# A change to a kernel

A Trainium2 kernel in raw Bass. Each change is traced through the code before it is run; then its result is given, and at the end why.

## The inputs

From the reference program:

~~~python
kernel_name = 'mk_gnn_ffn_d1_gnn_r32_b0f516'
~~~

The reference program's inputs, by name, type and shape:

~~~text
x: float32 [3125, 256]
src: int32 [53125]
dst: int32 [53125]
L0_gnn_Wq: float32 [256, 256]
L0_gnn_bq: float32 [256]
L0_gnn_Wk: float32 [256, 256]
L0_gnn_bk: float32 [256]
L0_gnn_Wv: float32 [256, 256]
L0_gnn_bv: float32 [256]
L0_gnn_Wskip: float32 [256, 256]
L0_gnn_bskip: float32 [256]
L0_gnn_ln1_g: float32 [256]
L0_gnn_ln1_b: float32 [256]
L0_gnn_W1: float32 [256, 1024]
L0_gnn_b1: float32 [1024]
L0_gnn_W2: float32 [1024, 256]
L0_gnn_b2: float32 [256]
L0_gnn_ln2_g: float32 [256]
L0_gnn_ln2_b: float32 [256]
L0_ffn_Wr: float32 [256, 8]
L0_ffn_br: float32 [8]
L0_ffn_W1: float32 [8, 256, 256]
L0_ffn_b1: float32 [8, 256]
L0_ffn_g1: float32 [8, 256]
L0_ffn_be1: float32 [8, 256]
L0_ffn_m1: float32 [8, 256]
L0_ffn_v1: float32 [8, 256]
L0_ffn_W2: float32 [8, 256, 256]
L0_ffn_b2: float32 [8, 256]
L0_ffn_g2: float32 [8, 256]
L0_ffn_be2: float32 [8, 256]
L0_ffn_m2: float32 [8, 256]
L0_ffn_v2: float32 [8, 256]
L0_ffn_Wo: float32 [8, 256, 256]
L0_ffn_bo: float32 [8, 256]
~~~

## The kernel

This version passes the check below. Parts that the changes do not touch are left out, as marked.

~~~python
from contextlib import ExitStack
import concourse.bass as bass
from concourse import mybir
F32 = mybir.dt.float32
BF16 = mybir.dt.bfloat16
F32R = mybir.dt.float32r
I32 = mybir.dt.int32
ALU = mybir.AluOpType
ACT = mybir.ActivationFunctionType
AX = mybir.AxisListType
P = 128
N, HID, E = 3125, 256, 53125
H, D = 4, 64
FF = 4 * HID
NB, BP = 25, 125
KC = HID // P
# ... lines 17 to 19 left out
TG, TP = 2, TILES // 2
# ... lines 21 to 23 left out
SG, SP_ = 2, STEPS // 2
# ... lines 25 to 28 left out
HW_ = D + 1
HALFW = H * HW_
# ... lines 31 to 36 left out
NQ, NA, NO = 4, 2, 4
GU = 5
G = NB // GU
# ... lines 40 to 42 left out
NE = 8
GNP = GN + 1
HALVES_P = [(0, 314), (314, GNP)]
NP = 2 * NE
# ... lines 47 to 51 left out
def project(nc, ctx, io, keep):
    c = ExitStack()
    with c:
# ... lines 55 to 58 left out
        def sem(name):
            return ctx.enter_context(nc.semaphore(name))
        xs = sb("xs", [BP, NB, HID])
        wqk = sb("wqk", [P, KC, 2 * HID])
        wvs = sb("wvs", [P, KC, 2 * HID])
# ... lines 64 to 71 left out
        xnT = sb("xnT", [P, 2, KC, BP])
# ... lines 73 to 85 left out
        before = sb("before", [TP, TG, NB])
# ... lines 87 to 106 left out
        psT = [pb(f"psT{b}", [P, 512]) for b in range(2)]
# ... lines 108 to 117 left out
        s_q, s_rest, s_row, s_pad = sem("s_q"), sem("s_rest"), sem("s_row"), sem("s_pad")
# ... lines 119 to 167 left out
        def _(pool):
# ... lines 169 to 176 left out
            nc.gpsimd.memset(mh[:, :], -0.5).then_inc(s_pad, 1)
            nc.gpsimd.memset(kvst[:, :, :], 0.0).then_inc(s_pad, 1)
            pool.wait_ge(s_pad, 1)
# ... lines 180 to 189 left out
            def split(t, b, first_use):
                pool.wait_ge(s_qh, t + 1)
                nc.gpsimd.tensor_tensor(r32[:, b, :], q32[:, b, :], q3[:, 0, bass.ds(t, 1), :].rearrange("p a d -> p (a d)"),
                                        ALU.subtract).then_inc(s_r1, 1)
                pool.wait_ge(s_qm, t + 1)
                nc.gpsimd.tensor_tensor(q3[:, 2, bass.ds(t, 1), :].rearrange("p a d -> p (a d)"), r32[:, b, :],
                                        q3[:, 1, bass.ds(t, 1), :].rearrange("p a d -> p (a d)"),
                                        ALU.subtract).then_inc(s_ql, 1)
            with pool.Fori(0, NB - 1, 2) as t:
                split(t, 0, False)
                split(t + 1, 1, False)
            split(NB - 1, 0, False)
        @block.scalar
        def _(act):
            def part(t, b):
                act.wait_ge(s_tr, t + 1)
                nc.scalar.activation(xnT[:, b, :, :], psT[b][:, 0:KC * BP].rearrange("p (k n) -> p k n", k=KC),
                                     ACT.Copy).then_inc(s_xt, 1)
            def high(t, b):
                act.wait_ge(s_q, t + 1)
                nc.scalar.activation(q3[:, 0, bass.ds(t, 1), :].rearrange("p a d -> p (a d)"), q32[:, b, :],
                                     ACT.Copy).then_inc(s_qh, 1)
            def middle(t, b):
                act.wait_ge(s_r1, t + 1)
                nc.scalar.activation(q3[:, 1, bass.ds(t, 1), :].rearrange("p a d -> p (a d)"), r32[:, b, :],
                                     ACT.Copy).then_inc(s_qm, 1)
            part(0, 0)
            with act.Fori(0, NB - 1, 2) as t:
                part(t + 1, 1)
                high(t, 0)
                middle(t, 0)
                part(t + 2, 0)
                high(t + 1, 1)
                middle(t + 1, 1)
            high(NB - 1, 0)
            middle(NB - 1, 0)
        @block.tensor
        def _(pe):
            pe.wait_ge(s_const, 4)
            pe.wait_ge(s_tab, 7)
            for g in range(TG):
                last = nc.tensor.matmul(psX[0][0:NB, 0:1], before[:, g, :], ones[0:TP, 0:1], start=(g == 0), stop=(g == TG - 1))
            last.then_inc(s_tabpe, 1)
# ... lines 233 to 237 left out
            def rows(t, b):
                pe.wait_ge(s_xn, t + 1)
                for k in range(KC):
                    last = nc.tensor.transpose(psT[b][:, k * BP:(k + 1) * BP], xn[:, b, k * P:(k + 1) * P],
                                               ident[0:BP, 0:BP])
                last.then_inc(s_tr, 1)
            def products(t, b, fresh):
# ... lines 245 to 247 left out
                for w, ps in ((wqk, psW[b][0]), (wvs, psW[b][1])):
                    for k in range(KC):
                        last = nc.tensor.matmul(ps[0:BP, :], xnT[:, b, k, :], w[:, k, :], start=(k == 0), stop=(k == KC - 1))
                last.then_inc(s_pr, 1)
# ... lines 252 to 264 left out
            for k, ps in ((0, psW[0][0]), (1, psW[0][1]), (2, psW[1][0])):
                for l in range(LT):
                    for g in range(SG):
                        a = drel[:, g, l * P:(l + 1) * P] if k == 1 else grec[:, g, k * TL + l * P:k * TL + (l + 1) * P]
                        at = l * STEPS + g * SP_
                        nc.tensor.transpose(ps[:, at:at + SP_], a, ident[0:SP_, 0:SP_])
            for k, ps in ((0, psT[0]), (1, psT[1]), (2, psW[1][1])):
                for l in range(LT):
                    for g in range(SG):
                        at = l * STEPS + g * SP_
                        last = nc.tensor.matmul(ps[0:1, at:at + SP_], mins[:, k, l, g:g + 1], ident[0:SP_, 0:SP_],
                                                start=True, stop=True)
            last.then_inc(s_tabpe, 1)
        @block.vector
        def _(dve):
# ... lines 280 to 319 left out
            dve.wait_ge(s_pad, 2)
# ... lines 321 to 373 left out
            def as_made(ps, n):
                return ps[0:n, 0:LT * STEPS].rearrange("p (l s) -> p l s", l=LT)
# ... lines 376 to 381 left out
            nc.vector.tensor_copy(by_step(pbrow[:, :]), as_made(psT[1], 1)).then_inc(s_tab, 1)
# ... lines 383 to 386 left out
            for h in range(H):
                for l in range(LT):
                    nc.vector.tensor_copy(keep["fwd"][:, :, h, 1 + l:W + 1:LT],
                                          psT[0][0:1, l * STEPS:(l + 1) * STEPS].rearrange("p (c j) -> p c j", c=C))
# ... lines 391 to 397 left out
def attend(nc, ctx, io, keep):
    c = ExitStack()
    with c:
# ... lines 401 to 404 left out
        def sem(name):
            return ctx.enter_context(nc.semaphore(name))
# ... lines 407 to 462 left out
        def live(i, j, fresh, lag=0):
# ... lines 464 to 517 left out
        def _(act):
            def at(i, j, fresh):
                m = CR * i + j // CP - 1
                jj = j % CP
                if staged(i, j, fresh):
                    if jj == 0:
                        act.wait_ge(s_mp, NT * m + T_IN)
                        nc.scalar.activation(nrow[:, 0:P], psM[0:R, P:2 * P], ACT.Copy).then_inc(s_nrow, 1)
                    if jj == 6:
                        act.wait_ge(s_mv, NV * m + V_FMIN)
                        nc.scalar.activation(fx[:, :], fm[:, :], ACT.Exp, scale=SCALE).then_inc(s_fx, 1)
                        act.wait_ge(s_mv, NV * m + V_DIFF)
                        out = ring[:, :, (j // CP - 1) % CR, :].rearrange("p w (h e) -> p h w e", h=H)[:, :, :, D]
                        nc.scalar.activation(out, dif[:, :, :], ACT.Exp, scale=SCALE).then_inc(s_exp, 1)
                if live(i, j, fresh, PV_LAG):
# ... lines 533 to 535 left out
                    for k in range(LT):
                        for h in range(H):
                            row = ring[:, LT * (sj % CP) + k, sj // CP, h * HW_:(h + 1) * HW_]
                            last = nc.scalar.activation(row[:, 0:D], row[:, 0:D], ACT.Copy, scale=row[:, D:HW_])
                    last.then_inc(s_pv, 1)
            walk(act, at)
        @block.tensor
        def _(pe):
            pe.wait_ge(s_set, 5)
            def expand(i, j, fresh):
# ... lines 546 to 551 left out
                for k in range(LT):
                    w = LT * jj + k
                    for part in range(3):
                        last = nc.tensor.matmul(psQ[j % NQ][:, k * HID:(k + 1) * HID], ohT[par][:, w * P:(w + 1) * P],
                                                q3[:, part, bass.ds(blk, 1), :].rearrange("p a d -> p (a d)"),
                                                start=(part == 0), stop=(part == 2))
                last.then_inc(s_qe, 1)
            def rest(i, j, fresh):
# ... lines 560 to 562 left out
                if live(i, j, fresh, SUM_LAG):
# ... lines 564 to 569 left out
                    for k in range(LT):
                        last = nc.tensor.matmul(psA[sj % NA][0:BP, 0:HALFW], oh[:, sj % NO, k, :],
                                                ring[:, LT * (sj % CP) + k, sj // CP, :], start=(k == 0), stop=(k == LT - 1))
                    last.then_inc(s_agg, 1)
# ... lines 574 to 755 left out
def mlp(nc, ctx, io, keep):
    c = ExitStack()
    with c:
# ... lines 759 to 762 left out
        def sem(name):
            return ctx.enter_context(nc.semaphore(name))
# ... lines 765 to 767 left out
        w1 = sb("w1", [P, KC, FF])
# ... lines 769 to 783 left out
        hT = sb("hT", [P, KC, GN])
# ... lines 785 to 799 left out
        psT = [pb(f"psT2{b}", [P, 512]) for b in range(2)]
        psF = [pb(f"psF{b}", [P, 512]) for b in range(3)]
# ... lines 802 to 820 left out
        def _(sp):
            def group(g, fresh):
                if not fresh:
                    sp.wait_ge(s_resu, g)
                sp.dma_start(res[:, :, :], res_v[:, bass.ds(g, 1), :, :].rearrange("p g u d -> p (g u) d")).then_inc(s_res, 16)
                if not fresh:
                    sp.wait_ge(s_xinu, g)
                sp.dma_start(xin[:, :, :], x_v[:, bass.ds(g, 1), :, :].rearrange("p g u d -> p (g u) d")).then_inc(s_xin, 16)
            group(0, True)
            for k, a in enumerate(("v1", "v2")):
# ... lines 831 to 836 left out
            for k, a in enumerate(("b1", "g1", "be1", "m1", "b2", "g2", "be2", "m2")):
# ... lines 838 to 846 left out
            with sp.Fori(1, G) as g:
                group(g, False)
                store(g - 1)
            store(G - 1)
            sp.wait_ge(s_x1o, 16 * G)
        @block.gpsimd
        def _(pool):
# ... lines 854 to 860 left out
            def root(g, k, m, s_m, s_v, s_r, out=None):
# ... lines 862 to 865 left out
                nc.gpsimd.tensor_tensor(rs[:, k, :] if out is None else out, ve[:, k, :], mh[:, :], ALU.pow).then_inc(s_r, 1)
# ... lines 867 to 869 left out
            with pool.Fori(0, G - 1) as g:
# ... lines 871 to 873 left out
            root(G - 1, 1, mv2, s_mv2, s_ve2, s_rs2)
            root3(G - 1)
        @block.scalar
        def _(act):
            def columns(g):
                for u in range(GU):
                    act.wait_ge(s_tr, GU * g + u + 1)
                    nc.scalar.activation(hT[:, :, u * BP:(u + 1) * BP],
                                         psT[u % 2][:, 0:KC * BP].rearrange("p (k n) -> p k n", k=KC), ACT.Copy).then_inc(s_hT, 1)
            def gelu(g, fresh):
                if not fresh:
                    act.wait_ge(s_fo, GU * g)
                for n, (m, (a, b)) in enumerate((m, ab) for m in range(FC) for ab in HALVES):
                    act.wait_ge(s_ff, 2 * FC * g + n + 1)
                    nc.scalar.activation(gT[:, m, a:b], psF[n % 3][:, 0:b - a], ACT.Gelu, bias=b1c[:, m:m + 1]).then_inc(s_ge, 1)
            columns(0)
            act.wait_ge(s_bc, 1)
            gelu(0, True)
            with act.Fori(1, G) as g:
                columns(g)
                gelu(g, False)
        @block.tensor
        def _(pe):
            def columns(g, fresh):
                pe.wait_ge(s_h, g + 1)
                for u in range(GU):
                    if not (fresh and u < 2):
                        pe.wait_ge(s_hT, GU * g + max(u - 1, 0))
                    for k in range(KC):
                        last = nc.tensor.transpose(psT[u % 2][:, k * BP:(k + 1) * BP], h[:, u, k * P:(k + 1) * P],
                                                   ident[0:BP, 0:BP])
                    last.then_inc(s_tr, 1)
            def first(g, fresh):
                pe.wait_ge(s_hT, GU * g + GU)
                for n, (m, (a, b)) in enumerate((m, ab) for m in range(FC) for ab in HALVES):
                    if not (fresh and n < 3):
                        pe.wait_ge(s_ge, 2 * FC * g + n - 2)
                    for k in range(KC):
                        last = nc.tensor.matmul(psF[n % 3][:, 0:b - a], w1[:, k, m * P:(m + 1) * P], hT[:, k, a:b],
                                                start=(k == 0), stop=(k == KC - 1))
                    last.then_inc(s_ff, 1)
            def second(g, fresh):
                pe.wait_ge(s_ge, 2 * FC * g + 2 * FC)
                for u in range(GU):
                    if not (fresh and u < 2):
                        pe.wait_ge(s_y, GU * g + max(u - 1, 0))
                    for m in range(FC):
                        last = nc.tensor.matmul(psO[u % 2][0:BP, 0:HID], gT[:, m, u * BP:(u + 1) * BP], w2[:, m, :],
                                                start=(m == 0), stop=(m == FC - 1))
                    last.then_inc(s_fo, 1)
            pe.wait_ge(s_row, 96)
            nc.tensor.transpose(psB[:, 0:FC], b1r[:, :], ident[0:FC, 0:FC]).then_inc(s_bt, 1)
            columns(0, True)
# ... lines 927 to 931 left out
            for k in range(4):
                last = nc.tensor.transpose(psB[:, 64 + k * NP:64 + (k + 1) * NP], sc[:, k, :], ident[0:NP, 0:NP])
            last.then_inc(s_scp, 1)
            columns(1, False)
            second(0, True)
            with pe.Fori(1, G - 1) as g:
                first(g, False)
                columns(g + 1, False)
                second(g, False)
            first(G - 1, False)
            second(G - 1, False)
        @block.vector
        def _(dve):
# ... lines 945 to 955 left out
            def norm1(g, fresh):
# ... lines 957 to 973 left out
                for u in range(GU):
                    last = nc.vector.tensor_scalar(y[:, u, :], y[:, u, :], mv[:, u, 0:1], rs[:, 0, u:u + 1],
                                                   ALU.subtract, ALU.mult)
                last.then_inc(s_ln1, 1)
# ... lines 978 to 985 left out
            def norm2(g):
# ... lines 987 to 994 left out
                dve.wait_ge(s_ln2, K2 * g + GU)
                held(dve, s_turn[1])
                for u in range(GU):
                    nc.vector.bn_aggr(mv2[:, u, :], st2[:, u, :]).then_inc(s_mv2, 1)
                dve.wait_ge(s_rs2, g + 1)
                for u in range(GU):
                    last = nc.vector.tensor_scalar(z[:, u, :], z[:, u, :], mv2[:, u, 0:1], rs[:, 1, u:u + 1],
                                                   ALU.subtract, ALU.mult)
                last.then_inc(s_ln2, 1)
                dve.wait_ge(s_ln2, K2 * g + GU + 1)
                nc.vector.tensor_tensor(z[:, :, :], z[:, :, :], rows(g2b), ALU.mult).then_inc(s_ln2, 1)
                dve.wait_ge(s_ln2, K2 * g + GU + 2)
                nc.vector.tensor_tensor(z[:, :, :], z[:, :, :], rows(be2), ALU.add).then_inc(s_ln2, 1)
                dve.wait_ge(s_ln2, K2 * g + GU + 3)
                dve.wait_ge(s_xin, 16 * g + 16)
                nc.vector.tensor_tensor(x1[:, bass.ds(GU * g, GU), :], z[:, :, :], xin[:, :, :], ALU.add).then_inc(s_xinu, 1)
                dve.wait_ge(s_xinu, g + 1)
                held(dve, s_turn[1])
                for u in range(GU):
                    nc.vector.bn_stats(st2[:, u, :], x1[:, bass.ds(GU * g + u, 1), :].rearrange("p t d -> p (t d)")).then_inc(s_st3, 1)
                dve.wait_ge(s_st3, GU * g + GU)
                held(dve, s_turn[1])
                for u in range(GU):
                    nc.vector.bn_aggr(mvs[:, u, :], st2[:, u, :]).then_inc(s_mvs, 1)
                dve.wait_ge(s_mvs, GU * g + GU)
                nc.vector.tensor_copy(mv3[:, bass.ds(GU * g, GU), :], mvs[:, :, :]).then_inc(s_mv3, 1)
            norm1(0, True)
            dve.wait_ge(s_prm, 128)
            dve.wait_ge(s_hvl, 16)
            for l in range(2):
                nc.vector.tensor_tensor(sc[:, 2 * l, :], prm[:, 4 * l + 1, :], hv[:, l, :], ALU.mult).then_inc(s_sc, 1)
                nc.vector.tensor_tensor(tmp[:, l, :], prm[:, 4 * l, :], prm[:, 4 * l + 3, :], ALU.subtract).then_inc(s_sc, 1)
            dve.wait_ge(s_sc, 4)
            for l in range(2):
                nc.vector.tensor_tensor(tmp[:, l, :], tmp[:, l, :], sc[:, 2 * l, :], ALU.mult).then_inc(s_tm, 1)
            dve.wait_ge(s_tm, 2)
            for l in range(2):
                nc.vector.tensor_tensor(sc[:, 2 * l + 1, :], tmp[:, l, :], prm[:, 4 * l + 2, :], ALU.add).then_inc(s_sc, 1)
            dve.wait_ge(s_scp, 1)
            nc.vector.tensor_copy(keep["scT"][:, :, :], psB[:, 64:64 + 4 * NP].rearrange("p (k n) -> p k n", k=4)).then_inc(s_scT, 1)
            with dve.Fori(0, G - 1) as g:
                norm1(g + 1, False)
                norm2(g)
            norm2(G - 1)
def experts(nc, ctx, io, keep):
    c = ExitStack()
    with c:
        def sb(name, shape, dt=F32):
            return c.enter_context(nc.sbuf_tensor(name, shape, dt))
        def pb(name, shape):
            return c.enter_context(nc.psum_tensor(name, shape, F32))
        def sem(name):
            return ctx.enter_context(nc.semaphore(name))
        ident, mv3, rs3, scT = keep["ident"], keep["mv3"], keep["rs3"], keep["scT"]
        wh = [sb(f"wh{l}", [P, NE, KC, HID], F32R) for l in range(3)]
        wl = [sb(f"wl{l}", [P, NE, KC, HID], F32R) for l in range(3)]
        we = sb("we", [P, 2, 3, KC, HID])
        wr = sb("wr", [P, KC, NE])
        wrh = sb("wrh", [P, KC, NE], F32R)
        wrl = sb("wrl", [P, KC, NE], F32R)
        br = sb("br", [BP, NE])
        bo = sb("bo", [NE, HID])
        xg = sb("xg", [BP, GU, HID])
        xres = sb("xres", [BP, GU, HID])
        xf = sb("xf", [P, 2, KC, BP])
        xh = sb("xh", [P, KC, GNP], F32R)
        xl = sb("xl", [P, KC, GNP], F32R)
        lg = sb("lg", [BP, GU, NE])
        mx = sb("mx", [BP, GU])
        ex = sb("ex", [BP, GU, NE])
        sm = sb("sm", [BP, GU])
        wt = sb("wt", [BP, GU, NE])
        wT = sb("wT", [NE, GN])
        hf = sb("hf", [P, 4, 314])
        h1h = sb("h1h", [P, 2, KC, GNP], F32R)
        h1l = sb("h1l", [P, 2, KC, GNP], F32R)
        h2h = sb("h2h", [P, KC, GNP], F32R)
        h2l = sb("h2l", [P, KC, GNP], F32R)
        o = sb("o", [BP, GU, HID])
        psT = [pb(f"psT3{b}", [P, 512]) for b in range(2)]
# ... lines 1075 to 1081 stand in the diff
        s_sm, s_tm = sem("e_sm"), sem("e_tm")
        s_turn = sem("e_turn_pool")
        s_f, s_r, s_l3, s_cb, s_out = sem("e_f"), sem("e_r"), sem("e_l3"), sem("e_cb"), sem("e_out")
        x1_v = io["x1"].rearrange("(g u p) d -> p g u d", p=BP, u=GU)
        out_v = io["out"].rearrange("(g u p) d -> p g u d", p=BP, u=GU)
        jobs = [(1, 0)] + [j for e in range(NE) for j in (([(1, e + 1)] if e + 1 < NE else []) + [(2, e)])]
        NJ = len(jobs)
# ... lines 1089 to 1094 stand in the diff
            def load(g, to, s):
                sp.dma_start(to[:, :, :], x1_v[:, bass.ds(g, 1), :, :].rearrange("p g u d -> p (g u) d")).then_inc(s, 16)
            def weights(e):
                if e >= 2:
                    sp.wait_ge(s_wl, 3 * e - 3)
                for l, a in enumerate(("W1", "W2", "Wo")):
                    sp.dma_start(we[:, e % 2, l, :, :], io["L0_ffn_" + a][e].rearrange("(k p) n -> p k n", p=P)).then_inc(s_we[e % 2], 16)
            load(0, xg, s_xgl)
            weights(0)
            sp.dma_start(wr[:, :, :], io["L0_ffn_Wr"].rearrange("(k p) e -> p k e", p=P)).then_inc(s_wr, 16)
            sp.dma_start(br[:, :], io["L0_ffn_br"].partition_broadcast(BP)).then_inc(s_wr, 16)
            sp.dma_start(bo[:, :], io["L0_ffn_bo"]).then_inc(s_wr, 16)
            weights(1)
            load(0, xres, s_xrl)
            sp.wait_ge(s_tr, GU)
            load(1, xg, s_xgl)
            for e in range(2, NE):
                weights(e)
            def group(g, left):
                if left >= 1:
                    sp.wait_ge(s_cb, IT * g + GU)
                    load(g + 1, xres, s_xrl)
                if left >= 2:
                    sp.wait_ge(s_tr, GU * g + 2 * GU)
                    load(g + 2, xg, s_xgl)
                sp.wait_ge(s_cb, IT * g + IT)
                sp.dma_start(out_v[:, bass.ds(g, 1), :, :].rearrange("p g u d -> p (g u) d"), o[:, :, :]).then_inc(s_out, 16)
            with sp.Fori(0, G - 2) as g:
                group(g, 2)
            group(G - 2, 1)
            group(G - 1, 0)
            sp.wait_ge(s_out, 16 * G)
        @block.gpsimd
        def _(pool):
            nc.gpsimd.memset(xf[:, 0, 0, 0:2], 0.0).then_inc(s_pad, 1)
# ... lines 1130 to 1195 stand in the diff
                        pe.wait_ge(s_xT, GU * g + u - 1)
                    for k in range(KC):
                        last = nc.tensor.transpose(psT[u % 2][:, k * BP:(k + 1) * BP], xg[:, u, k * P:(k + 1) * P],
                                                   ident[0:BP, 0:BP])
                    last.then_inc(s_tr, 1)
            def split_product(out, ws, xs, first=True, last=True):
                n = [(k, i) for k in range(KC) for i in ((1, 0), (0, 1), (0, 0))]
                n.sort(key=lambda ki: ki[1] == (0, 0))
                for at, (k, (iw, ix)) in enumerate(n):
                    mm = nc.tensor.matmul(out, ws(k)[iw], xs(k)[ix], start=(at == 0), stop=(at == len(n) - 1))
                return mm
            def router(g):
                pe.wait_ge(s_xT, GU * g + GU)
                pe.wait_ge(s_xl, GU * g + GU)
                for u in range(GU):
                    c0, c1 = u * BP, (u + 1) * BP
                    last = split_product(psT[0][0:BP, 256 + u * NE:256 + (u + 1) * NE],
                                         lambda k: (xh[:, k, c0:c1], xl[:, k, c0:c1]), lambda k: (wrh[:, k, :], wrl[:, k, :]))
                last.then_inc(s_lg, 1)
            def weights(g):
                pe.wait_ge(s_wt, g + 1)
                for b, us in ((0, (0, 1, 2)), (1, (3, 4))):
                    for n, u in enumerate(us):
                        last = nc.tensor.transpose(psT[b][0:NE, n * BP:(n + 1) * BP], wt[:, u, :], ident[0:BP, 0:BP])
                    last.then_inc(s_wtp, 1)
            def biases(g):
                pe.wait_ge(s_wT, 2 * g + 2)
                for u in range(GU):
                    if u < 2:
                        if not (isinstance(g, int) and g == 0):
                            pe.wait_ge(s_cb, IT * g)
                    else:
                        pe.wait_ge(s_cb, IT * g + u - 1)
                    nc.tensor.matmul(psO[u % 2][0:BP, 0:HID], wT[:, u * BP:(u + 1) * BP], bo[:, :], start=True, stop=True
                                     ).then_inc(s_l3, 1)
            def third(g, e):
                q = jobs.index((2, e))
                pe.wait_ge(s_rl, JF * NJ * g + JF * q + JF)
                if isinstance(g, int) and g == 0:
                    pe.wait_ge(s_wl, 3 * e + 3)
                for u in range(GU):
                    n = GU * (e + 1) + u
                    c0, c1 = u * BP, (u + 1) * BP
                    pe.wait_ge(s_cb, IT * g + n - 1)
# ... lines 1240 to 1247 stand in the diff
                    if fresh:
                        pe.wait_ge(s_wl, 3 * e + layer)
                    for n, (m, a, b) in enumerate(parts):
                        if q or not fresh:
                            pe.wait_ge(s_r, JF * NJ * g + JF * (q - 1) + n + 1)
                        split_product(
                            psF[n][:, 0:b - a],
                            lambda k: (wh[layer - 1][:, e, k, m * P:(m + 1) * P], wl[layer - 1][:, e, k, m * P:(m + 1) * P]),
                            lambda k: (xh[:, k, a:b], xl[:, k, a:b]) if layer == 1
                            else (h1h[:, e % 2, k, a:b], h1l[:, e % 2, k, a:b])).then_inc(s_f, 1)
                    if q == 1:
# ... lines 1259 to 1270 stand in the diff
            group(0, True, False)
            with pe.Fori(1, G - 1) as g:
                group(g, False, False)
            group(G - 1, False, True)
        @block.vector
        def _(dve):
            def normal(g):
                dve.wait_ge(s_xgl, 16 * g + 16)
                for u in range(GU):
                    last = nc.vector.tensor_scalar(xg[:, u, :], xg[:, u, :],
                                                   mv3[:, bass.ds(GU * g + u, 1), 0:1].rearrange("p t s -> p (t s)"),
                                                   rs3[:, bass.ds(GU * g + u, 1)], ALU.subtract, ALU.mult)
                last.then_inc(s_xg, 1)
            def softmax(g):
                dve.wait_ge(s_lg, g + 1)
                nc.vector.tensor_tensor(lg[:, :, :], psT[0][0:BP, 256:256 + GU * NE].rearrange("p (u e) -> p u e", u=GU),
                                        br[:, :].unsqueeze(1).broadcast_to([BP, GU, NE]), ALU.add).then_inc(s_sx, 1)
                dve.wait_ge(s_sx, 3 * g + 1)
                nc.vector.tensor_reduce(mx[:, :], lg[:, :, :], AX.X, ALU.max).then_inc(s_sx, 1)
                dve.wait_ge(s_sx, 3 * g + 2)
                nc.vector.tensor_tensor(lg[:, :, :], lg[:, :, :], mx[:, :].unsqueeze(2).broadcast_to([BP, GU, NE]),
                                        ALU.subtract).then_inc(s_sx, 1)
                dve.wait_ge(s_ex, g + 1)
                nc.vector.tensor_reduce(sm[:, :], ex[:, :, :], AX.X, ALU.add).then_inc(s_sm, 1)
                dve.wait_ge(s_sm, 2 * g + 1)
                nc.vector.reciprocal(mx[:, :], sm[:, :]).then_inc(s_sm, 1)
# ... lines 1297 to 1314 stand in the diff
                        nc.vector.tensor_tensor(o[:, u, :], ps, xres[:, u, :], ALU.add).then_inc(s_cb, 1)
                    else:
# ... lines 1317 to 1322 stand in the diff
                    nc.vector.tensor_copy(wh[l][:, e, :, :], we[:, e % 2, l, :, :]).then_inc(s_wh, 1)
                for l in range(3):
# ... lines 1325 to 1345 stand in the diff
    io["roots"] = nc.dram_tensor("variance_roots", [2, NE * HID], F32, kind="Internal").ap()
    io["x1"] = nc.dram_tensor("after_graph_layer", [N, HID], F32, kind="Internal").ap()
    io["res"] = nc.dram_tensor("residual", [N, HID], F32, kind="Internal").ap()
    io["rec"] = nc.dram_tensor("tile_records", [TILES, 3 * TL], F32, kind="Internal").ap()
    io["drel"] = nc.dram_tensor("step_destinations", [STEPS, TL], BF16, kind="Internal").ap()
    with ExitStack() as ctx:
        keep = {}
        def sb(stack, name, shape, dt=F32):
            keep[name] = stack.enter_context(nc.sbuf_tensor("k_" + name, shape, dt))
        sb(ctx, "ident", [P, P])
        sb(ctx, "iotaF", [P, P])
        sb(ctx, "iotaP", [P, 1])
        sb(ctx, "one", [1, 1])
        sb(ctx, "ones", [P, 1])
        sb(ctx, "mv3", [BP, NB, 2])
        sb(ctx, "rs3", [BP, NB])
        sb(ctx, "scT", [P, 4, NP])
        with ExitStack() as summed:
            sb(summed, "acc", [BP, NB, HALFW])
            with ExitStack() as graph:
                sb(graph, "q3", [BP, 3, NB, HID], BF16)
                sb(graph, "brow", [1, STEPS], I32)
                sb(graph, "srcI", [P, LT * STEPS], I32)
                for n in ("dstR", "startN", "valN"):
                    sb(graph, n, [P, LT * STEPS])
                for n in ("fwd", "bwd"):
                    sb(graph, n, [1, C, H, W + 1], BF16)
                sb(graph, "nxt", [1, C, H, W], BF16)
                project(nc, ctx, io, keep)
                attend(nc, ctx, io, keep)
            mlp(nc, ctx, io, keep)
        experts(nc, ctx, io, keep)
_INS = ["x", "src", "dst"] + ["L0_gnn_" + n for n in (
    "Wq", "bq", "Wk", "bk", "Wv", "bv", "Wskip", "bskip", "ln1_g", "ln1_b", "W1", "b1", "W2", "b2", "ln2_g", "ln2_b")] + [
    "L0_ffn_" + n for n in ("Wr", "br", "W1", "b1", "g1", "be1", "m1", "v1", "W2", "b2", "g2", "be2", "m2", "v2", "Wo", "bo")]
def kernel(**inputs):
    import numpy as _np
    import concourse.bacc as _bacc
    from concourse import mybir as _mybir
    from concourse.bass_utils import run_bass_kernel_spmd as _run
    nc = _bacc.Bacc("TRN2", target_bir_lowering=False, num_devices=1)
    arrays, io = {}, {}
    for name in _INS:
        a = _np.ascontiguousarray(inputs[name])
        arrays[f"in_{name}"] = a
        io[name] = nc.dram_tensor(f"in_{name}", a.shape, _mybir.dt.from_np(a.dtype), kind="ExternalInput").ap()
    io["out"] = nc.dram_tensor("out_0", (N, HID), _mybir.dt.float32, kind="ExternalOutput").ap()
    build(nc, io)
    r = _run(nc, [arrays], core_ids=[0])
    return r.results[0]["out_0"]
~~~

## The check

Each version is built for the chip and then run in the instruction-level simulator with its race detector on. The run must end, and the outputs must be finite and agree with the reference within bounds. A version can fail by a data race, a semaphore race, a deadlock, NaN or inf, wrong values, a read of memory that it has not written, or a refusal by the build. The simulator fills memory that was never written with NaN and refuses most reads of bytes that still belong to an earlier tile. The race detector takes semaphore waits and drains, with what follows from them, as order. Queue order serves between TensorE's matmuls and transposes, except in the row-tile case below; on another engine it does not order a compute instruction's write after an earlier compute instruction's read, whatever the distance. It also counts as data races, when nothing orders them, two engines on one PSUM bank and 32-partition quadrant, reads included; two matmuls from different row tiles of one tiling mode into one bank and quadrant; and two Pool instructions in which different Q7 cores both read or both write the same 16 partitions, the cores being counted from each operand's start partition. A wait on an engine's compute instruction covers its earlier compute instructions. Most reads of SBUF or PSUM bytes last written under another tensor's name are refused, padding included.

## Change 1, to the kernel above

~~~diff
--- before.py
+++ after.py
@@ -1075,7 +1075,7 @@
         psF = [pb(f"psF3{b}", [P, 512]) for b in range(4)]
         psO = [pb(f"psO3{b}", [P, 512]) for b in range(2)]
         s_wr, s_pad, s_wh, s_wl, s_wrs = sem("e_wr"), sem("e_pad"), sem("e_wh"), sem("e_wl"), sem("e_wrs")
-        s_xl, s_rl = sem("e_xl"), sem("e_rl")
+        s_xh, s_xl, s_rh, s_rl = sem("e_xh"), sem("e_xl"), sem("e_rh"), sem("e_rl")
         s_we, s_xgl, s_xrl = [sem("e_we0"), sem("e_we1")], sem("e_xgl"), sem("e_xrl")
         s_xg, s_tr, s_xT, s_lg = sem("e_xg"), sem("e_tr"), sem("e_xT"), sem("e_lg")
         s_sx, s_ex, s_wt, s_wtp, s_wT = sem("e_sx"), sem("e_ex"), sem("e_wt"), sem("e_wtp"), sem("e_wT")
@@ -1089,6 +1089,12 @@
         JF = 4
         parts = [(m, a, b) for m in range(KC) for a, b in HALVES_P]
         IT = GU * (NE + 1)
+        def in_turn(job, columns, last_group):
+            for q in range(NJ):
+                job(q)
+                if not last_group and q in COLUMNS:
+                    columns(COLUMNS[q])
+        COLUMNS = {NJ - 3: (0, 1, 2, 3), NJ - 2: (4,)}
         block = c.enter_context(nc.Block())
         @block.sync
         def _(sp):
@@ -1130,66 +1136,63 @@
             pool.wait_ge(s_pad, 1)
             for t in (xh, xl):
                 nc.gpsimd.tensor_copy(t[:, :, GN:GNP], xf[:, 0, 0:1, 0:2].rearrange("p a n -> p n a")).then_inc(s_pad, 1)
-            def columns(g):
-                for u in range(GU):
-                    pool.wait_ge(s_xT, GU * g + u + 1)
+            def columns(g, us):
+                for u in us:
+                    pool.wait_ge(s_xh, GU * g + u + 1)
                     held(pool, s_turn)
                     nc.gpsimd.tensor_tensor(xl[:, :, u * BP:(u + 1) * BP], xf[:, u % 2, :, :], xh[:, :, u * BP:(u + 1) * BP],
                                             ALU.subtract).then_inc(s_xl, 1)
             def group(g, last_group):
-                for q, (layer, e) in enumerate(jobs):
-                    if q == NJ - 2 and not last_group:
-                        columns(g + 1)
+                def job(q):
+                    layer, e = jobs[q]
                     for n, (m, a, b) in enumerate(parts):
-                        pool.wait_ge(s_r, JF * NJ * g + JF * q + n + 1)
+                        pool.wait_ge(s_rh, JF * NJ * g + JF * q + n + 1)
                         held(pool, s_turn)
                         high = h1h[:, e % 2, m, a:b] if layer == 1 else h2h[:, m, a:b]
                         low = h1l[:, e % 2, m, a:b] if layer == 1 else h2l[:, m, a:b]
                         nc.gpsimd.tensor_tensor(low, hf[:, n, 0:b - a], high, ALU.subtract).then_inc(s_rl, 1)
-            columns(0)
+                in_turn(job, lambda us: columns(g + 1, us), last_group)
+            columns(0, range(GU))
             with pool.Fori(0, G - 1) as g:
                 group(g, False)
             group(G - 1, True)
         @block.scalar
         def _(act):
-            def columns(g, fresh=False):
-                for u in range(GU):
+            def columns(g, us, fresh=False):
+                for u in us:
                     act.wait_ge(s_tr, GU * g + u + 1)
                     if not (fresh and u < 2):
                         act.wait_ge(s_xl, GU * g + u - 1)
-                    ps = psT[u % 2][:, 0:KC * BP].rearrange("p (k n) -> p k n", k=KC)
-                    nc.scalar.activation(xh[:, :, u * BP:(u + 1) * BP], ps, ACT.Copy)
-                    nc.scalar.activation(xf[:, u % 2, :, :], ps, ACT.Copy).then_inc(s_xT, 1)
+                    nc.scalar.activation(xf[:, u % 2, :, :], psT[u % 2][:, 0:KC * BP].rearrange("p (k n) -> p k n", k=KC),
+                                         ACT.Copy).then_inc(s_xT, 1)
             def router(g):
                 act.wait_ge(s_sx, 3 * g + 3)
                 nc.scalar.activation(ex[:, :, :], lg[:, :, :], ACT.Exp).then_inc(s_ex, 1)
             def group(g, fresh, last_group):
-                for q, (layer, e) in enumerate(jobs):
+                def job(q):
+                    layer, e = jobs[q]
                     if q == 1:
                         router(g)
-                    if q == NJ - 2 and not last_group:
-                        columns(g + 1)
+                    col = 2 * e
                     for n, (m, a, b) in enumerate(parts):
                         act.wait_ge(s_f, JF * NJ * g + JF * q + n + 1)
                         if not (fresh and q == 0):
                             act.wait_ge(s_rl, JF * NJ * g + JF * (q - 1) + n + 1)
-                        high = h1h[:, e % 2, m, a:b] if layer == 1 else h2h[:, m, a:b]
-                        col = 2 * e + m
-                        for out in (high, hf[:, n, 0:b - a]):
-                            last = nc.scalar.activation(out, psF[n][:, 0:b - a], ACT.Relu, bias=scT[:, 2 * layer - 1, col:col + 1],
-                                                        scale=scT[:, 2 * layer - 2, col:col + 1])
-                        last.then_inc(s_r, 1)
+                        nc.scalar.activation(hf[:, n, 0:b - a], psF[n][:, 0:b - a], ACT.Relu,
+                                             bias=scT[:, 2 * layer - 1, col + m:col + m + 1],
+                                             scale=scT[:, 2 * layer - 2, col + m:col + m + 1]).then_inc(s_r, 1)
+                in_turn(job, lambda us: columns(g + 1, us), last_group)
             act.wait_ge(s_pad, 3)
-            columns(0, True)
+            columns(0, range(GU), True)
             group(0, True, False)
             with act.Fori(1, G - 1) as g:
                 group(g, False, False)
             group(G - 1, False, True)
         @block.tensor
         def _(pe):
-            def columns(g):
+            def columns(g, us):
                 pe.wait_ge(s_xg, g + 1)
-                for u in range(GU):
+                for u in us:
                     if u < 2 and not (isinstance(g, int) and g == 0):
                         pe.wait_ge(s_wT, 2 * g)
                     if u >= 2:
@@ -1240,8 +1243,9 @@
                     split_product(psO[n % 2][0:BP, 0:HID], lambda k: (h2h[:, k, c0:c1], h2l[:, k, c0:c1]),
                                   lambda k: (wh[2][:, e, k, :], wl[2][:, e, k, :])).then_inc(s_l3, 1)
             def group(g, fresh, last_group):
-                for q, (layer, e) in enumerate(jobs):
-                    if layer == 2 and e >= 1:
+                def job(q):
+                    layer, e = jobs[q]
+                    if layer == 2 and e >= 1 and (q != NJ - 2 or last_group):
                         third(g, e - 1)
                     if layer == 2:
                         pe.wait_ge(s_rl, JF * NJ * g + JF * jobs.index((1, e)) + JF)
@@ -1259,12 +1263,18 @@
                         weights(g)
                     if q == 2:
                         biases(g)
-                    if (layer, e) == (1, NE - 1) and not last_group:
-                        columns(g + 1)
+                def next_columns(us):
+                    if 0 in us:
+                        columns(g + 1, us[:2])
+                        third(g, jobs[NJ - 2][1] - 1)
+                        columns(g + 1, us[2:])
+                    else:
+                        columns(g + 1, us)
+                in_turn(job, next_columns, last_group)
                 third(g, NE - 1)
                 if not last_group:
                     router(g + 1)
-            columns(0)
+            columns(0, range(GU))
             pe.wait_ge(s_wr, 48)
             pe.wait_ge(s_wrs, 2)
             router(0)
@@ -1297,18 +1307,18 @@
                 dve.wait_ge(s_sm, 2 * g + 2)
                 nc.vector.tensor_tensor(wt[:, :, :], ex[:, :, :], mx[:, :].unsqueeze(2).broadcast_to([BP, GU, NE]),
                                         ALU.mult).then_inc(s_wt, 1)
+            def transposed(g):
                 dve.wait_ge(s_wtp, 2 * g + 1)
                 nc.vector.tensor_copy(wT[:, 0:3 * BP], psT[0][0:NE, 0:3 * BP]).then_inc(s_wT, 1)
                 dve.wait_ge(s_wtp, 2 * g + 2)
                 nc.vector.tensor_copy(wT[:, 3 * BP:GN], psT[1][0:NE, 0:2 * BP]).then_inc(s_wT, 1)
-            def sums(g, fresh):
-                if not fresh:
-                    dve.wait_ge(s_out, 16 * g)
-                dve.wait_ge(s_xrl, 16 * g + 16)
-                for n in range(IT):
-                    u, e = n % GU, n // GU - 1
-                    if fresh and u == 0 and e + 3 < NE:
-                        split(e + 3)
+            def columns(g, us):
+                for u in us:
+                    dve.wait_ge(s_xT, GU * g + u + 1)
+                    nc.vector.tensor_copy(xh[:, :, u * BP:(u + 1) * BP], xf[:, u % 2, :, :]).then_inc(s_xh, 1)
+            def sums(g, e):
+                for u in range(GU):
+                    n = GU * (e + 1) + u
                     dve.wait_ge(s_l3, IT * g + n + 1)
                     ps = psO[n % 2][0:BP, 0:HID]
                     if e < 0:
@@ -1317,6 +1327,37 @@
                         dve.wait_ge(s_cb, IT * g + n + 1 - GU)
                         nc.vector.scalar_tensor_tensor(out=o[:, u, :], in0=ps, scalar=wt[:, u, e:e + 1], in1=o[:, u, :],
                                                        op0=ALU.mult, op1=ALU.add).then_inc(s_cb, 1)
+            def group(g, fresh, last_group):
+                def job(q):
+                    layer, e = jobs[q]
+                    if layer == 2 and e >= 1 and (q != NJ - 2 or last_group):
+                        sums(g, e - 1)
+                    for n, (m, a, b) in enumerate(parts):
+                        dve.wait_ge(s_r, JF * NJ * g + JF * q + n + 1)
+                        high = h1h[:, e % 2, m, a:b] if layer == 1 else h2h[:, m, a:b]
+                        nc.vector.tensor_copy(high, hf[:, n, 0:b - a]).then_inc(s_rh, 1)
+                    if q == 0:
+                        softmax(g)
+                    if q == 1:
+                        transposed(g)
+                    if q == 2:
+                        if not fresh:
+                            dve.wait_ge(s_out, 16 * g)
+                        dve.wait_ge(s_xrl, 16 * g + 16)
+                        sums(g, -1)
+                    if fresh and layer == 1 and 1 <= e < NE - 1:
+                        split(e + 1)
+                    if q == 4 and not last_group:
+                        normal(g + 1)
+                def next_columns(us):
+                    if 0 in us:
+                        columns(g + 1, us[:2])
+                        sums(g, jobs[NJ - 2][1] - 1)
+                        columns(g + 1, us[2:])
+                    else:
+                        columns(g + 1, us)
+                in_turn(job, next_columns, last_group)
+                sums(g, NE - 1)
             def split(e):
                 for l in range(3):
                     dve.wait_ge(s_we[e % 2], 48 * (e // 2) + 48)
@@ -1325,21 +1366,17 @@
                     dve.wait_ge(s_wh, 3 * e + l + 1)
                     nc.vector.tensor_tensor(wl[l][:, e, :, :], we[:, e % 2, l, :, :], wh[l][:, e, :, :], ALU.subtract).then_inc(s_wl, 1)
             normal(0)
-            split(0)
+            columns(0, range(GU))
             dve.wait_ge(s_wr, 48)
             nc.vector.tensor_copy(wrh[:, :, :], wr[:, :, :]).then_inc(s_wrs, 1)
             dve.wait_ge(s_wrs, 1)
             nc.vector.tensor_tensor(wrl[:, :, :], wr[:, :, :], wrh[:, :, :], ALU.subtract).then_inc(s_wrs, 1)
+            split(0)
             split(1)
-            softmax(0)
-            normal(1)
-            sums(0, True)
+            group(0, True, False)
             with dve.Fori(1, G - 1) as g:
-                softmax(g)
-                normal(g + 1)
-                sums(g, False)
-            softmax(G - 1)
-            sums(G - 1, False)
+                group(g, False, False)
+            group(G - 1, False, True)
 def build(nc, io):
     io = dict(io)
     io["kv"] = nc.dram_tensor("kv_rows", [N, KVW], F32, kind="Internal").ap()
~~~

### Trace

**Step 1. The diff, hunk by hunk.**
- Semaphores: `s_xh` and `s_rh` are added.
- `in_turn` and `COLUMNS = {NJ - 3: (0, 1, 2, 3), NJ - 2: (4,)}` place the next group's columns after jobs 13 and 14.
- Pool: `columns(g, us)` waits on `s_xh`, and job waits on `s_rh`.
- ACT: `columns` and job write only `xf` and `hf`, one activation each, incrementing `s_xT` and `s_r`.
- PE: `columns(g, us)`; `third` before job 14 moves between columns 1 and 2.
- DVE: `softmax` is split into `softmax` and `transposed`; new `columns` writes `xh`; `sums(g, e)` is cut per expert; `group` copies `hf` to `h1h`/`h2h`; the start is reordered.

**Step 2. The job list.** With NE = 8, jobs are 0 (1,0), 1 (1,1), 2 (2,0), 3 (1,2), 4 (2,1), and so on to 11 (1,6), 12 (2,5), 13 (1,7), 14 (2,6), 15 (2,7). NJ = 16. The skipped `third` and `sums` at q = 14 concern expert 5, and `jobs[NJ - 2][1] - 1` is 5. With `last_group` there are no columns and the condition `or last_group` restores the call. PE and DVE carry the same condition, so expert 5 is handled exactly once in each.

**Step 3. Is `xf` overwritten before its two readers finish?** ACT waits `s_xl >= GU*g + u - 1` before `xf[:, u % 2]`. For u = 2 in group 0 this is 1, so Pool finished tile 0. Pool's subtraction waited `s_xh >= 1`, so the DVE copy of tile 0 had finished too. For u = 0 of group 1 the value is 4, while slot 0 was last read by tile 4, the fifth `s_xl`. The value alone is short by one. ACT has by then passed `s_rl` waits of group 0's jobs, and Pool issues those after `columns(0, ...)`; a wait covers the earlier Pool work. At a middle group the Pool order is job 14, column 4, job 15, and next-group ACT jobs wait on `s_rl` of job 15. Both readers are covered.

**Step 4. `xh`: writer, readers, pad.** DVE writes `xh[:, :, u * BP:(u + 1) * BP]` after `s_xT`. The last reads of the old `xh` are job 13's matmuls. PE issues the transposes of group g+1 after them; `s_tr`, then ACT, then `s_xT` carry that to DVE. Pool's `xl` write follows `s_xh`, hence the same order. New data reaches PE through `router`, which waits `s_xl >= GU*g + GU`, and Pool waited `s_xh` for each tile. The pad column 625 is written by Pool before `s_pad` 3; ACT's `s_pad` wait stands ahead of every `s_xT`. Shapes are [P, 2, 125] on both sides, SBUF to SBUF, and DVE already converts FP32 to F32R for `wh`.

**Step 5. `hf`, `h1h`, `h2h`.** ACT reuses `hf[:, n]` after `s_rl` of job q-1 part n. Pool waited `s_rh`, so both readers are finished. PE reuses `psF[n]` after `s_r` of job q-1; ACT now has a single read there, and it carries the increment.
- `h1h[e % 2]` at job 3 (1,2): the old reader is job 2 (2,0). DVE's copy waits `s_r` of job 3, whose ACT read waited `s_f` of job 3, issued behind job 2 on PE.
- `h2h` at job 14: the old reader is `third(g, 5)`, now issued between columns 1 and 2, still ahead of job 14's matmuls. Job 15 has `third(g, 6)` ahead. The next group first writes `h2h` at job 2, well behind `third(g, 7)`.
- PE's reads wait `s_rl` of the producing job, which implies the DVE copy.

**Step 6. Does the column exchange deadlock?** After job 13 in group g, PE transposes tiles 0 and 1; `s_xg >= g + 2` came from `normal(g + 1)` at q = 4, and `s_wT >= 2(g+1)` from `transposed(g)`. ACT copies them, and DVE `columns` 0 and 1 produce `s_xh`. PE `third(g, 5)` needs `s_rl` of job 12 and `s_cb >= 45g + 29` upward; DVE gave 30 in `sums(g, 4)` at job 12 and is now in `sums(g, 5)`. PE then does tiles 2 and 3 with `s_xT` counts +1 and +2, already given. DVE `columns` 2 and 3 wait for those, ACT wants `s_xl` +1 and +2, and Pool is in its own columns. Job 14 follows on all engines, then tile 4, then `third(g, 6)` against `sums(g, 6)`. Every engine walks one order; no cycle appears.

**Step 7. The first trips.** DVE: `normal(0)`, `columns(0)`, `wrs`, `split(0)`, `split(1)`. ACT's tile 2 needs `s_xl` 1, which needs `s_xh` 1, which DVE supplies before any weight work. SP waits `s_tr` 5, loads xg 1, and then `weights(2)` wants `s_wl >= 3`, given by `split(0)`. Job 3 wants `s_wl >= 7`; `split(2)` runs at DVE job 1 (e = 1). `split(7)` runs at job 11 (e = 6), ahead of job 13, which wants at least 22. `weights(7)` waits `s_wl >= 18`, given by `split(5)` at job 7. SP's `group(0)` waits behind these loads, yet group 0 uses only xres 0 and xg 1, both already requested.

**Step 8. Softmax and biases in the new places.** DVE does job 0's copies, then `softmax(g)`; it needs `s_ex`, from ACT's `router` at the head of job 1, which needs only `s_sx`. PE's job 1 needs `s_r` of job 0, then `weights` needs `s_wt`. DVE's job 1 copies need PE's job 1, issued before `weights`. `transposed` then frees `biases` at job 2, against `sums(g, -1)` after job 2's copies. All waits point backward. `s_out >= 16g` and `s_xrl` come from SP steps depending on group g-1 only.

**Step 9. DVE writes after its own reads.** `wt` is read by `sums(g, 7)` and rewritten by the next softmax. Queue order would not serve, but `dve.wait_ge(s_sm, 2 * g + 2)` waits on a later DVE instruction and so covers the earlier ones. `mx` is likewise behind the `s_sx` wait. `wT` is read by PE; `s_l3` was waited for. `o` is behind `s_out` and the `s_cb` waits.

**Step 10. PSUM banks.** `psT[0]` is shared by columns, logits and weight transposes. `router(g + 1)` waits `s_xT` for tile 4 before writing; `softmax` reads before `s_wt`; columns wait `s_wT`. `psO[n % 2]` keeps the `s_cb` wait of n-1. No two engines overlap in one bank.

**Step 11. Unseen parts.** `held` is not printed; Pool's number of calls per group is unchanged. The total of semaphores is not visible; growth is two.

**Step 12. Weighing.** No fault was found. The riskiest new access is DVE's read of `xf` beside ACT's next write, closed by `pool.wait_ge(s_xh, GU * g + u + 1)` under ACT's `s_xl` wait. The forecast is a pass; the remaining doubt lies in the unprinted `held` and in the many reordered waits.

Verdict before the run: it passes the check (chance of passing: 88 in 100).

### Result

The version passed the check.

## Why change 1 passed

A near version failed with a data race:

~~~text
RaceCondition: Single-core race (core 0)
WRITE(xf) without proper synchronization with prior op READ(xf) which is Pool instruction #628, but this WRITE is only synchronized with Pool instructions through #625.
Prior Instruction I-9981 :  PL TensorCopy out=[dt.float32r@xl_set+625:[[1252, 128], [626, 2]]] in=[dt.float32@xf_set:[[500, 128], [1, 2]]]  update:S[e_pad]++1
Current Instruction I-10550 : ACT Activation wait:S[e_tr]>=1 out=[dt.float32@xf_set:[[500, 128], [1, 250]]] in=[dt.float32@psT30_set:[[512, 128], [1, 250]], 0, 1, 0] func=ActivationFunctionType.Copy  update:S[e_xT]++1
~~~

From that version to this one:

~~~diff
--- before.py
+++ after.py
@@ -1183,4 +1183,5 @@
                                              scale=scT[:, 2 * layer - 2, col + m:col + m + 1]).then_inc(s_r, 1)
                 in_turn(job, lambda us: columns(g + 1, us), last_group)
+            act.wait_ge(s_pad, 3)
             columns(0, range(GU), True)
             group(0, True, False)
@@ -1330,5 +1331,5 @@
                 def job(q):
                     layer, e = jobs[q]
-                    if layer == 2 and e >= 1:
+                    if layer == 2 and e >= 1 and (q != NJ - 2 or last_group):
                         sums(g, e - 1)
                     for n, (m, a, b) in enumerate(parts):
@@ -1349,5 +1350,12 @@
                     if q == 4 and not last_group:
                         normal(g + 1)
-                in_turn(job, lambda us: columns(g + 1, us), last_group)
+                def next_columns(us):
+                    if 0 in us:
+                        columns(g + 1, us[:2])
+                        sums(g, jobs[NJ - 2][1] - 1)
+                        columns(g + 1, us[2:])
+                    else:
+                        columns(g + 1, us)
+                in_turn(job, next_columns, last_group)
                 sums(g, NE - 1)
             def split(e):
~~~

The easiest place to break is the first reuse of `xf`. Before any tile arrives, Pool's `nc.gpsimd.memset(xf[:, 0, 0, 0:2], 0.0)` zeroes two elements of slot 0, and two `tensor_copy` instructions read them to fill the pad columns of `xh` and `xl`. Each of these three instructions raises `s_pad` by 1. ACT then overwrites slot 0 with tile 0, and for `fresh and u < 2` its `s_xl` wait is skipped, leaving `s_tr` alone, which comes from TensorE. The line that orders the overwrite is `act.wait_ge(s_pad, 3)` ahead of `columns(0, range(GU), True)`: only the memset and both copies can bring the count to 3.

The near version lacks that line; it also places DVE's `sums` for expert 5 differently, which the message does not concern. Its message pairs READ(xf) by I-9981, the `TensorCopy` into `xl_set+625` that updates `e_pad`, with I-10550, the ACT Copy that waits only `S[e_tr]>=1`. The write was synchronized with Pool through #625, and the read is #628.

The rule is on the skill page for the architecture: engines run in parallel and synchronize only through semaphores. The kernel before the change has the same `s_pad` wait, which protected the old ACT writes of `xf`. For later tiles the `s_xl` wait, behind Pool's `s_xh` wait, covers the tile readers, except at tile 0 of a later group, where its count is one short and ACT's `s_rl` waits cover them.

On a chip. No chip run of this version is shown, and a pass in the simulator leaves that open.

The trace in hindsight. The forecast was right. Step 4 cited the deciding line, "ACT's `s_pad` wait stands ahead of every `s_xT`", but used it only for the pad column of `xh`, not for ACT's overwrite of `xf`. Step 3 is false in its question about "its two readers": slot 0 of `xf` is also read by Pool's two pad copies, besides the DVE copy and the Pool subtraction. Its semaphore counts, 1 for tile 2 and 4 for tile 0 of group 1, recount correctly. Step 12 therefore closed the risk with the `s_xh` and `s_xl` lines, although `s_xl` is not waited for on the first two tiles. Step 11 rested on the unprinted `held`; the pass settles that doubt and the semaphore total for the simulator run and build.

To carry over. When a buffer doubles as scratch for a set-up step, list those set-up reads among its readers, and check that a first-trip write which skips the steady wait still waits for all of them.
